# Winograd product pipeline of two attention blocks: deferred tail steps, step order, background sums and scratch slots

A Trainium2 kernel in Tile, reviewed for correctness before it was run.

## The reference

~~~python
import numpy as np
import jax
import jax.numpy as jnp
def _softmax(x, axis=-1):
    return jax.nn.softmax(x, axis=axis)
def _gelu(x):
    return jax.nn.gelu(x, approximate=True)
def _silu(x):
    return jax.nn.silu(x)
def _sigmoid(x):
    return jax.nn.sigmoid(x)
def _layernorm(x, axis=-1, eps=1e-5):
    m = jnp.mean(x, axis=axis, keepdims=True)
    v = jnp.var(x, axis=axis, keepdims=True)
    return (x - m) / jnp.sqrt(v + eps)
def _scatter_add(tgt, idx, src, axis=0):
    return tgt.at[idx].add(src)
def _segment_sum(src, seg, n):
    return jax.ops.segment_sum(src, seg, n)
kernel_name = 'mk_conv_seq_d2_conv_nchw512_f4ee38'
def setup_inputs(seed: int = 0):
    np.random.seed(seed)
    _w = jnp.asarray
    def _rec_inputs():
        import jax
        import jax.numpy as jnp
        _gk = jax.random.key(seed)
        x = -0.0002928 + 1 * jax.random.normal(jax.random.fold_in(_gk, 1), (8, 512, 32, 32), jnp.float32)
        return x
    x = _rec_inputs()
    def _L0_conv_setup():
        import jax, jax.numpy as jnp
        import numpy as np
        GROUPS = 32
        EPS = 1e-05
        NUM_HEADS = 8
        def group_norm(x, weight, bias):
            B, C, H, W = x.shape
            xg = x.reshape(B, GROUPS, C // GROUPS, H, W)
            mean = jnp.mean(xg, axis=(2, 3, 4), keepdims=True)
            var = jnp.var(xg, axis=(2, 3, 4), keepdims=True)
            xn = ((xg - mean) * jax.lax.rsqrt(var + EPS)).reshape(B, C, H, W)
            return xn * weight[None, :, None, None] + bias[None, :, None, None]
        key = jax.random.key(seed)
        ks = jax.random.split(key, 5)
        B, C, H, W = (8, 512, 32, 32)
        x = jax.random.normal(ks[0], (B, C, H, W), dtype=jnp.float32)
        gn_weight = jnp.ones((C,), dtype=jnp.float32)
        gn_bias = jnp.zeros((C,), dtype=jnp.float32)
        w_qkv = jax.random.normal(ks[1], (3 * C, C), dtype=jnp.float32) * (1.0 / np.sqrt(C))
        b_qkv = jax.random.normal(ks[2], (3 * C,), dtype=jnp.float32) * 0.02
        w_proj = jax.random.normal(ks[3], (C, C), dtype=jnp.float32) * (1.0 / np.sqrt(C))
        b_proj = jax.random.normal(ks[4], (C,), dtype=jnp.float32) * 0.02
        return {'x': x, 'gn_weight': gn_weight, 'gn_bias': gn_bias, 'w_qkv': w_qkv, 'b_qkv': b_qkv, 'w_proj': w_proj, 'b_proj': b_proj}
    _L0_conv_all = _L0_conv_setup()
    _L0_conv_in = {k: v for k, v in _L0_conv_all.items() if k in ('gn_weight', 'gn_bias', 'w_qkv', 'b_qkv', 'w_proj', 'b_proj', )}
    del _L0_conv_all
    def _L1_conv_setup():
        import jax, jax.numpy as jnp
        import numpy as np
        EPS = 1e-05
        GROUPS = 8
        def group_norm(x, gamma, beta, groups=GROUPS, eps=EPS):
            b, c, h, w = x.shape
            xg = x.reshape(b, groups, c // groups, h, w)
            mu = xg.mean(axis=(2, 3, 4), keepdims=True)
            var = xg.var(axis=(2, 3, 4), keepdims=True)
            xn = ((xg - mu) * jax.lax.rsqrt(var + eps)).reshape(b, c, h, w)
            return xn * gamma[None, :, None, None] + beta[None, :, None, None]
        def conv1x1(x, w, bias):
            return jnp.einsum('oc,bchw->bohw', w, x) + bias[None, :, None, None]
        key = jax.random.key(seed)
        ks = jax.random.split(key, 10)
        B, C, H, W = (32, 512, 32, 32)
        s = 1.0 / np.sqrt(C)
        inp = {'x': jax.random.normal(ks[0], (B, C, H, W), jnp.float32), 'gamma': jnp.ones((C,), jnp.float32), 'beta': jnp.zeros((C,), jnp.float32), 'q_w': jax.random.normal(ks[1], (C, C), jnp.float32) * s, 'q_b': jnp.zeros((C,), jnp.float32), 'k_w': jax.random.normal(ks[2], (C, C), jnp.float32) * s, 'k_b': jnp.zeros((C,), jnp.float32), 'v_w': jax.random.normal(ks[3], (C, C), jnp.float32) * s, 'v_b': jnp.zeros((C,), jnp.float32), 'p_w': jax.random.normal(ks[4], (C, C), jnp.float32) * s, 'p_b': jnp.zeros((C,), jnp.float32)}
        return inp
    _L1_conv_all = _L1_conv_setup()
    _L1_conv_in = {k: v for k, v in _L1_conv_all.items() if k in ('gamma', 'beta', 'q_w', 'q_b', 'k_w', 'k_b', 'v_w', 'v_b', 'p_w', 'p_b', )}
    del _L1_conv_all
    return {
        "x": x,
        "L0_conv_gn_weight": _L0_conv_in["gn_weight"],
        "L0_conv_gn_bias": _L0_conv_in["gn_bias"],
        "L0_conv_w_qkv": _L0_conv_in["w_qkv"],
        "L0_conv_b_qkv": _L0_conv_in["b_qkv"],
        "L0_conv_w_proj": _L0_conv_in["w_proj"],
        "L0_conv_b_proj": _L0_conv_in["b_proj"],
        "L1_conv_gamma": _L1_conv_in["gamma"],
        "L1_conv_beta": _L1_conv_in["beta"],
        "L1_conv_q_w": _L1_conv_in["q_w"],
        "L1_conv_q_b": _L1_conv_in["q_b"],
        "L1_conv_k_w": _L1_conv_in["k_w"],
        "L1_conv_k_b": _L1_conv_in["k_b"],
        "L1_conv_v_w": _L1_conv_in["v_w"],
        "L1_conv_v_b": _L1_conv_in["v_b"],
        "L1_conv_p_w": _L1_conv_in["p_w"],
        "L1_conv_p_b": _L1_conv_in["p_b"],
    }
def reference(x, L0_conv_gn_weight, L0_conv_gn_bias, L0_conv_w_qkv, L0_conv_b_qkv, L0_conv_w_proj, L0_conv_b_proj, L1_conv_gamma, L1_conv_beta, L1_conv_q_w, L1_conv_q_b, L1_conv_k_w, L1_conv_k_b, L1_conv_v_w, L1_conv_v_b, L1_conv_p_w, L1_conv_p_b):
    import jax
    import jax.numpy as jnp
    def _L0_conv_ref(x, gn_weight, gn_bias, w_qkv, b_qkv, w_proj, b_proj):
        import jax, jax.numpy as jnp
        import numpy as np
        GROUPS = 32
        EPS = 1e-05
        NUM_HEADS = 8
        def group_norm(x, weight, bias):
            B, C, H, W = x.shape
            xg = x.reshape(B, GROUPS, C // GROUPS, H, W)
            mean = jnp.mean(xg, axis=(2, 3, 4), keepdims=True)
            var = jnp.var(xg, axis=(2, 3, 4), keepdims=True)
            xn = ((xg - mean) * jax.lax.rsqrt(var + EPS)).reshape(B, C, H, W)
            return xn * weight[None, :, None, None] + bias[None, :, None, None]
        B, C, H, W = x.shape
        T = H * W
        nh = NUM_HEADS
        h = group_norm(x, gn_weight, gn_bias)
        qkv = jnp.einsum('oc,bct->bot', w_qkv, h.reshape(B, C, T)) + b_qkv[None, :, None]
        qkv = qkv.reshape(B * nh, 3 * C // nh, T)
        ch = C // nh
        q, k, v = (qkv[:, :ch], qkv[:, ch:2 * ch], qkv[:, 2 * ch:])
        scale = 1.0 / np.sqrt(np.sqrt(ch))
        weight = jnp.einsum('bct,bcs->bts', q * scale, k * scale)
        weight = jax.nn.softmax(weight.astype(jnp.float32), axis=-1).astype(weight.dtype)
        a = jnp.einsum('bts,bcs->bct', weight, v)
        a = a.reshape(B, C, T)
        out = jnp.einsum('oc,bct->bot', w_proj, a) + b_proj[None, :, None]
        return x + out.reshape(B, C, H, W)
    def _L1_conv_ref(x, gamma, beta, q_w, q_b, k_w, k_b, v_w, v_b, p_w, p_b):
        import jax, jax.numpy as jnp
        import numpy as np
        EPS = 1e-05
        GROUPS = 8
        def group_norm(x, gamma, beta, groups=GROUPS, eps=EPS):
            b, c, h, w = x.shape
            xg = x.reshape(b, groups, c // groups, h, w)
            mu = xg.mean(axis=(2, 3, 4), keepdims=True)
            var = xg.var(axis=(2, 3, 4), keepdims=True)
            xn = ((xg - mu) * jax.lax.rsqrt(var + eps)).reshape(b, c, h, w)
            return xn * gamma[None, :, None, None] + beta[None, :, None, None]
        def conv1x1(x, w, bias):
            return jnp.einsum('oc,bchw->bohw', w, x) + bias[None, :, None, None]
        b, c, h, w = x.shape
        xn = group_norm(x, gamma, beta)
        q = conv1x1(xn, q_w, q_b).reshape(b, c, h * w).transpose(0, 2, 1)
        k = conv1x1(xn, k_w, k_b).reshape(b, c, h * w)
        v = conv1x1(xn, v_w, v_b).reshape(b, c, h * w).transpose(0, 2, 1)
        scale = 1.0 / jnp.sqrt(jnp.asarray(c, x.dtype))
        attn = jax.nn.softmax(jnp.einsum('bqc,bck->bqk', q, k) * scale, axis=-1)
        out = jnp.einsum('bqk,bkc->bqc', attn, v).transpose(0, 2, 1).reshape(b, c, h, w)
        return x + conv1x1(out, p_w, p_b)
    def _gn(v, G=32, eps=1e-5):
        B_, C_, H_, W_ = v.shape
        g = v.reshape(B_, G, C_ // G, H_, W_)
        m = jnp.mean(g, axis=(2, 3, 4), keepdims=True)
        s = jnp.var(g, axis=(2, 3, 4), keepdims=True)
        return ((g - m) / jnp.sqrt(s + eps)).reshape(v.shape)
    def _ln_c(v, eps=1e-6):
        m = jnp.mean(v, axis=1, keepdims=True)
        s = jnp.var(v, axis=1, keepdims=True)
        return (v - m) / jnp.sqrt(s + eps)
    def _ln_t(v, eps=1e-5):
        m = jnp.mean(v, axis=-1, keepdims=True)
        s = jnp.var(v, axis=-1, keepdims=True)
        return (v - m) / jnp.sqrt(s + eps)
    def _to_tokens(v):
        B_, C_, H_, W_ = v.shape
        return v.reshape(B_, C_, H_ * W_).transpose(0, 2, 1)
    def _from_tokens(t, like):
        B_, C_, H_, W_ = like.shape
        return t.transpose(0, 2, 1).reshape(B_, C_, H_, W_)
    x = _L0_conv_ref(x, L0_conv_gn_weight, L0_conv_gn_bias, L0_conv_w_qkv, L0_conv_b_qkv, L0_conv_w_proj, L0_conv_b_proj)
    x = _L1_conv_ref(x, L1_conv_gamma, L1_conv_beta, L1_conv_q_w, L1_conv_q_b, L1_conv_k_w, L1_conv_k_b, L1_conv_v_w, L1_conv_v_b, L1_conv_p_w, L1_conv_p_b)
    return x
~~~

## The kernel before

This version deadlocked:

~~~text
DeadlockException: Deadlock detected!
Tile t0_k0_0_484 (needed by I-485, InstTensorCopy from kernel.py::173) is waiting for a slot of tag 't0' of pool 'upool' (bufs=1); all of that tag's slots are held by t0_q0_0_425.
If the tiles on a line above must be live at the same time, raise bufs= for their tag or give some of them another tag.
  line 745, in kernel: with tile.TileContext(nc) as tc:
~~~

~~~python
from contextlib import ExitStack
import concourse.bass as bass
import concourse.tile as tile
from concourse import mybir
from concourse.bass import ds, ts
from concourse.masks import make_identity
from concourse._compat import with_exitstack
F32 = mybir.dt.float32
I32 = mybir.dt.int32
AF = mybir.ActivationFunctionType
ALU = mybir.AluOpType
AX = mybir.AxisListType
P = 128
EPS = 1e-5
NBIG = 33
RECIPROCALS_MIN, RECIPROCALS_MAX = 1e-20, 1e20
PARAMS = ["gn_w0", "gn_b0", "bq0", "bk0", "bv0", "bp0", "gn_w1", "gn_b1", "bq1", "bk1", "bv1", "bp1"]
@with_exitstack
def two_attention_blocks_kernel(
    ctx: ExitStack,
    tc: tile.TileContext,
    x: bass.AP,
    w: bass.AP,
    params: bass.AP,
    gmat: bass.AP,
    out: bass.AP,
):
    nc = tc.nc
    B, C, T = x.shape
    KC = C // P
    HT = T // 2
    NS = T // P
    const = ctx.enter_context(tc.tile_pool(name="const", bufs=1))
    small = ctx.enter_context(tc.tile_pool(name="small", bufs=3))
    par = const.tile([P, 4 * len(PARAMS)], F32, name="par")
    nc.scalar.dma_start(par, params)
    gm = const.tile([P, 2, P], F32, name="gm")
    nc.scalar.dma_start(gm, gmat.rearrange("l p m -> p l m"))
    ident = const.tile([P, P], F32, name="ident")
    make_identity(nc, ident)
    ones = const.tile([P, P], F32, name="ones")
    nc.vector.memset(ones, 1.0)
    mhalf = const.tile([P, KC], F32, name="mhalf")
    nc.vector.memset(mhalf, -0.5)
    low_recs = const.tile([P, 2, P], F32, name="low_recs")
    nc.vector.memset(low_recs, 1.0)
    all_recs = const.tile([P, 2, P], F32, name="all_recs")
    nc.gpsimd.memset(all_recs, 0.0)
    def matmul(*args, **kw):
        tc.keep_in_program_order(nc.tensor.matmul(*args, **kw))
    def transpose(*args):
        tc.keep_in_program_order(nc.tensor.transpose(*args))
    def pcols(name):
        i = 4 * PARAMS.index(name)
        return par[:, i : i + 4]
    def pcol(name, c):
        return pcols(name)[:, c : c + 1]
    ubias = const.tile([P, KC], F32, name="ubias")
    obias = [const.tile([P, KC], F32, name=f"obias{i}") for i in range(2)]
    dram = ctx.enter_context(tc.tile_pool(name="dram", bufs=1, space=bass.MemoryType.DRAM))
    products = {n: dram.tile([C, C], F32, name=f"product_{n}") for n in "mz"}
    weights = {"q": w[0], "k": w[1], "v": w[2], "p": w[3], **products}
    class GroupNorm:
        def __init__(self, layer, uid):
            self.layer, self.uid = layer, uid
            self.mv = small.tile([P, KC, 2], F32, tag="mv", name=f"mv_{uid}")
            self.st = [None] * KC
        def half_stats(self, c, half, xh):
            if self.st[c] is None:
                self.st[c] = small.tile([P, 2, 6], F32, tag="bnst", bufs=4, name=f"bnst_{self.uid}_{c}")
            nc.vector.bn_stats(self.st[c][:, half, :], xh)
        def end_stats(self, c):
            nc.vector.bn_aggr(self.mv[:, c, :], self.st[c])
        def stats(self, c, xt):
            for i in range(2):
                self.half_stats(c, i, xt[:, ts(i, HT)])
            self.end_stats(c)
        def group_mean(self, ps):
            mean, var = self.mv[:, :, 0], self.mv[:, :, 1]
            matmul(ps, gm[:, self.layer, :], mean, start=True, stop=True)
            self.gmean = small.tile([P, KC], F32, tag="gmean", name=f"gmean_{self.uid}")
            nc.vector.tensor_copy(self.gmean, ps)
            d = small.tile([P, KC], F32, tag="d", name=f"d_{self.uid}")
            nc.vector.tensor_sub(d, mean, self.gmean)
            d2 = small.tile([P, KC], F32, tag="d2", name=f"d2_{self.uid}")
            nc.vector.tensor_mul(d2, d, d)
            self.dv = small.tile([P, KC], F32, tag="dv", name=f"dv_{self.uid}")
            nc.vector.tensor_add(self.dv, d2, var)
        def affine(self, ps):
            matmul(ps, gm[:, self.layer, :], self.dv, start=True, stop=True)
            ve = small.tile([P, KC], F32, tag="ve", name=f"ve_{self.uid}")
            nc.vector.tensor_scalar(ve, ps, EPS, None, ALU.add)
            rstd = small.tile([P, KC], F32, tag="rstd", name=f"rstd_{self.uid}")
            nc.gpsimd.tensor_tensor(rstd, ve, mhalf, ALU.pow)
            self.s = small.tile([P, KC], F32, tag="s", name=f"s_{self.uid}")
            nc.vector.tensor_mul(self.s, rstd, pcols(f"gn_w{self.layer}"))
            ms = small.tile([P, KC], F32, tag="ms", name=f"ms_{self.uid}")
            nc.vector.tensor_mul(ms, self.gmean, self.s)
            self.b = small.tile([P, KC], F32, tag="b", name=f"b_{self.uid}")
            nc.vector.tensor_sub(self.b, pcols(f"gn_b{self.layer}"), ms)
        def apply(self, engine, dst, src, c):
            s, b = self.s[:, c : c + 1], self.b[:, c : c + 1]
            if engine is nc.scalar:
                nc.scalar.activation(dst, src, AF.Identity, bias=b, scale=s)
            else:
                engine.tensor_scalar(dst, src, s, b, ALU.mult, ALU.add)
    def left_sums(lo, hi, s124, add, sub):
        n = len(lo)
        s1, s2, s4 = ([f(j) for j in range(n)] for f in s124)
        a11, a21, a12, a22 = [l[0] for l in lo], [l[1] for l in lo], [h[0] for h in hi], [h[1] for h in hi]
        steps = [lambda j=j: add(s1[j], a21[j], a22[j]) for j in range(n)]
        steps += [lambda j=j: sub(s2[j], s1[j], a11[j]) for j in range(n)]
        steps += [lambda j=j: sub(a21[j], a11[j], a21[j]) for j in range(n)]
        steps += [lambda j=j: sub(s4[j], a12[j], s2[j]) for j in range(n)]
        return {1: a11, 2: a12, 3: s4, 4: a22, 5: s1, 6: s2, 7: a21}, steps
    def right_sums(lo, hi, t124, sub):
        n = len(lo)
        t1, t2, t4 = ([f(j) for j in range(n)] for f in t124)
        b11, b12, b21, b22 = [l[0] for l in lo], [l[1] for l in lo], [h[0] for h in hi], [h[1] for h in hi]
        steps = []
        for j in range(n):
            steps.append(lambda j=j: sub(t1[j], b12[j], b11[j]))
            steps.append(lambda j=j: sub(t2[j], b22[j], t1[j]))
            steps.append(lambda j=j: sub(b12[j], b22[j], b12[j]))
            steps.append(lambda j=j: sub(t4[j], b21[j], t2[j]))
        return {1: b11, 2: b21, 3: b22, 4: t4, 5: t1, 6: t2, 7: b12}, steps
    def main_path(ctx):
        big = ctx.enter_context(tc.tile_pool(name="big", bufs=NBIG))
        wpool = ctx.enter_context(tc.tile_pool(name="wpool", bufs=3))
        upool = ctx.enter_context(tc.tile_pool(name="upool", bufs=1))
        rpool = ctx.enter_context(tc.tile_pool(name="rpool", bufs=2))
        rowpool = ctx.enter_context(tc.tile_pool(name="rows", bufs=3, space=bass.MemoryType.DRAM))
        spool = ctx.enter_context(tc.tile_pool(name="spill", bufs=2, space=bass.MemoryType.DRAM))
        ps_sc = ctx.enter_context(tc.tile_pool(name="ps_sc", bufs=3, space=bass.MemoryType.PSUM))
        ps_acc = ctx.enter_context(tc.tile_pool(name="ps_acc", bufs=2, space=bass.MemoryType.PSUM))
        def big_tile(name, shape=(P, T)):
            return big.tile(list(shape), F32, tag="big", name=name)
        def pair_tile(name):
            return big_tile(name, (P, 2, HT))
        def acc_tile(name):
            return ps_acc.tile([P, HT], F32, tag="acc", name=name)
        def sc_tile(name):
            return ps_sc.tile([P, 2, HT], F32, tag="sc", name=name)
        def load_x(b, c, what):
            t = big_tile(f"{what}_{b}_{c}")
            nc.sync.dma_start(t, x[b, c * P : (c + 1) * P, :])
            return t
        background = []
        def run_background(n):
            for _ in range(min(n, len(background))):
                background.pop(0)()
        tail = []
        def finish():
            while tail:
                tail.pop(0)()
        def wino(uid, mm, done, hooks=(), after=(), back=2):
            hooks = list(hooks)
            ps, t1, u2, u3 = {}, {}, {}, {}
            bank = {1: "a", 2: "a", 6: "b", 7: "b", 4: "b", 5: "c", 3: "c"}
            def u_tile(what, i):
                return upool.tile([P, HT], F32, tag=f"{what}{i}", name=f"{what}{i}_{uid}")
            def upper(t, i, what):
                t[i] = u_tile(what, i)
                nc.vector.tensor_add(t[i], ps["b"][:, i, :], t1[i])
            def step(p):
                start = bank[p] not in ps
                if start:
                    ps[bank[p]] = sc_tile(f"ps{bank[p]}_{uid}")
                for i in range(2):
                    mm(p, i, ps[bank[p]][:, i, :], start)
                    if p == 1:
                        t1[i] = u_tile("t", i)
                        nc.scalar.copy(t1[i], ps["a"][:, i, :])
                    elif p == 2:
                        done(i, 0, 0, ps["a"][:, i, :], None)
                    elif p == 6:
                        upper(u2, i, "u")
                    elif p == 7:
                        upper(u3, i, "w")
                        done(i, 1, 1, ps["c"][:, i, :], u3[i])
                    elif p == 4:
                        done(i, 1, 0, ps["b"][:, i, :], t1[i])
                    elif p == 3:
                        done(i, 0, 1, ps["c"][:, i, :], u2[i])
                run_background(back)
                for f in hooks.pop(0) if hooks else ():
                    f()
            step(1)
            finish()
            for p in (6, 2, 5, 7):
                step(p)
            tail.extend([lambda: step(4), lambda: step(3), *after])
        wdram = {n: dram.tile([P, 7, 2, C // 2], F32, name=f"sums_{n}") for n in weights}
        def weight_factors(t):
            return {p: t[:, p - 1, :, :] for p in range(1, 8)}
        def prepare(n):
            t = wpool.tile([P, 7, 2, C // 2], F32, tag="w", name=f"prepare_{n}")
            half = lambda kh, mh: weights[n][ts(kh, C // 2), ts(mh, C // 2)].rearrange("(k p) m -> p k m", p=P)
            f = weight_factors(t)
            for p, kh, mh in ((1, 0, 0), (7, 0, 1), (4, 1, 1), (2, 1, 0)):
                nc.sync.dma_start(f[p], half(kh, mh))
            _, steps = left_sums(
                [(f[1], f[7])], [(f[2], f[4])], (lambda j: f[5], lambda j: f[6], lambda j: f[3]),
                nc.vector.tensor_add, nc.vector.tensor_sub,
            )
            return t, steps
        def keep(n, t):
            nc.sync.dma_start(wdram[n], t)
        uses = []
        for b in range(B):
            uses += ["v", "p", "q", "k", "m", "z"] if b + 1 < B else ["p", "m", "z"]
        loaded = []
        def load_weight():
            if uses:
                n = uses.pop(0)
                t = wpool.tile([P, 7, 2, C // 2], F32, tag="w", name=f"w_{n}_{len(uses)}")
                nc.sync.dma_start(t, wdram[n])
                loaded.append((n, t))
        def weight(n):
            name, t = loaded.pop(0)
            assert name == n
            return weight_factors(t)
        def image_factors(h, uid):
            tiles = [pair_tile(f"t{i}_{uid}") for i in (1, 2, 4)]
            halves = lambda t: (t[:, :HT], t[:, HT:])
            return right_sums(
                [halves(t) for t in h[:2]], [halves(t) for t in h[2:]],
                [lambda j, t=t: t[:, j, :] for t in tiles], nc.vector.tensor_sub,
            )
        def by_channel(wf, hf, uid, done, **kw):
            def mm(p, i, ps, start):
                for k in range(2):
                    matmul(ps, wf[p][:, k, ts(i, P)], hf[p][k], start=start and k == 0, stop=k == 1, skip_group_check=True)
            wino(uid, mm, done, **kw)
        def by_token(wf, hf, name, **kw):
            out = [big_tile(f"{name}_{j}", (P, 2, C)) for j in range(NS // 2)]
            def mm(p, i, ps, start):
                for jj in range(2):
                    for k in range(2):
                        matmul(
                            ps[:, ts(jj, C // 2)], hf[p][k][:, ts(2 * i + jj, P)], wf[p][:, k, :],
                            start=start and (jj, k) == (0, 0), stop=(jj, k) == (1, 1), skip_group_check=True,
                        )
            def done(i, r, c, ps, u):
                dst = out[2 * c + i][:, :, ts(r, C // 2)]
                src = ps.rearrange("p (a b) -> p a b", a=2)
                if u is None:
                    nc.scalar.copy(dst, src)
                else:
                    nc.vector.tensor_add(dst, src, u.rearrange("p (a b) -> p a b", a=2))
            wino(name, mm, done, **kw)
            return out
        def biased(out, bias):
            def done(i, r, c, ps, u):
                oc = 2 * r + i
                dst = out[oc][:, ts(c, HT)]
                if u is None:
                    nc.scalar.activation(dst, ps, AF.Identity, bias=bias[:, oc : oc + 1])
                else:
                    nc.vector.scalar_tensor_tensor(dst, ps, bias[:, oc : oc + 1], u, ALU.add, ALU.add)
            return done
        def channel_tiles(name):
            return [big_tile(f"{name}_{c}") for c in range(KC)]
        def conv(wf, hf, bias, name, **kw):
            out = channel_tiles(name)
            by_channel(wf, hf, name, biased(out, bias), **kw)
            return out
        def reciprocals(total, uid, across):
            sums = acc_tile(f"sums_{uid}")[:, : 2 * P].rearrange("p (a b) -> p a b", a=2)
            for i in range(4):
                matmul(sums[ts(i, 32), :, :], ones[:, :32], total[:, :, ts(i, P)], start=True, stop=True)
            rc = rpool.tile([P, 2, P], F32, tag="rc", name=f"rc_{uid}")
            nc.vector.reciprocal(rc, sums)
            nc.vector.tensor_tensor(low_recs, low_recs, rc, ALU.min)
            nc.gpsimd.tensor_tensor(all_recs, all_recs, rc, ALU.add)
            rows = rowpool.tile([2, 4, P], F32, tag="rows", name=f"rows_{uid}")
            nc.sync.dma_start(rows.rearrange("j i n -> i j n"), rc[0:P:32, :, :])
            if across:
                r = pair_tile(f"r_{uid}")
                for j in range(2):
                    row = rows[j : j + 1].rearrange("j i n -> j (i n)")
                    nc.sync.dma_start(r[:, j, :], row.to_broadcast([P, HT]))
            else:
                r = rpool.tile([P, HT], F32, tag="r", name=f"r_{uid}")
                for j in range(2):
                    row = rows[j : j + 1].rearrange("j i n -> j (i n)")
                    nc.sync.dma_start(r[ts(j, 64), :], row.to_broadcast([64, HT]))
            return r
        def attention0(b, q, k, v, extra):
            a = channel_tiles(f"a0_{b}")
            scaled = None
            for hp in range(KC):
                for tb in range(2):
                    uid = f"0_{b}_{hp}_{tb}"
                    total = pair_tile(f"sum_{uid}")
                    es = []
                    for s in range(NS):
                        sc = sc_tile(f"sc_{uid}_{s}")
                        for j in range(2):
                            matmul(
                                sc[:, j, :], k[hp][ts(j, 64), ts(s, P)], q[hp][ts(j, 64), ts(tb, HT)],
                                start=True, stop=True,
                            )
                        e = pair_tile(f"e_{uid}_{s}")
                        nc.scalar.activation(e, sc, AF.Exp, scale=(C // 8) ** -0.5)
                        if s == 1:
                            nc.vector.tensor_add(total, es[0], e)
                        elif s > 1:
                            nc.vector.tensor_add(total, total, e)
                        es.append(e)
                    for f in extra.pop(0) if extra else ():
                        f()
                    if scaled:
                        scaled()
                    av = acc_tile(f"av_{uid}")
                    for s in range(NS):
                        for j in range(2):
                            matmul(
                                av[ts(j, 64), :], v[s // 2][:, s % 2, hp * P + j * 64 : hp * P + (j + 1) * 64],
                                es[s][:, j, :], start=(s == 0), stop=(s == NS - 1),
                            )
                    for f in extra.pop(0) if extra else ():
                        f()
                    r = reciprocals(total, uid, False)
                    def scaled(hp=hp, tb=tb, av=av, r=r):
                        nc.vector.tensor_mul(a[hp][:, ts(tb, HT)], av, r)
            assert not extra
            return a, scaled
        def scores1(b, gf, hf, uid):
            e = [big_tile(f"e_{uid}_{s}") for s in range(NS)]
            total = pair_tile(f"sum_{uid}")
            flat = total.rearrange("p a b -> p (a b)")
            scale = C**-0.5
            tiles = {}
            halves = lambda t: (t[:, :HT], t[:, HT:])
            ef = {p: [] for p in range(1, 8)}
            for j in range(2):
                def mm(p, i, ps, start):
                    for k in range(2):
                        matmul(
                            ps, hf[p][k][:, ts(2 * j + i, P)], gf[p][k], start=start and k == 0, stop=k == 1, skip_group_check=True
                        )
                def done(i, r, c, ps, u):
                    s = 4 * c + 2 * j + i
                    dst = e[s][:, ts(r, HT)]
                    if u is None:
                        nc.scalar.activation(dst, ps, AF.Exp, scale=scale)
                    else:
                        nc.vector.tensor_add(dst, ps, u)
                        nc.scalar.activation(dst, dst, AF.Exp, scale=scale)
                    if (r, c) == (1, 0):
                        if s == 0:
                            background.append(lambda: nc.gpsimd.tensor_copy(flat, e[0]))
                        else:
                            background.append(lambda: nc.vector.tensor_add(flat, flat, e[s]))
                    elif (r, c) == (0, 1):
                        background.append(lambda: nc.vector.tensor_add(flat, flat, e[s]))
                        if i == 1:
                            t = [pair_tile(f"t{n}_{uid}_{j}") for n in (1, 2, 4)]
                            fs, steps = right_sums(
                                [halves(e[2 * j + n]) for n in range(2)], [halves(e[4 + 2 * j + n]) for n in range(2)],
                                [lambda n, t=t: t[:, n, :] for t in t], nc.vector.tensor_sub,
                            )
                            for p in fs:
                                ef[p] += fs[p]
                            background.extend(steps)
                wino(f"sc_{uid}_{j}", mm, done)
            return e, total, ef
        def values1(b, zf, ef, r, xt, uid, hooks):
            def mm(p, i, ps, start):
                for k in range(4):
                    matmul(
                        ps, zf[p][k // 2][:, k % 2, ts(i, P)], ef[p][k], start=start and k == 0, stop=k == 3, skip_group_check=True
                    )
            def done(i, row, c, ps, u):
                oc = 2 * row + i
                o = upool.tile([P, HT], F32, tag="o", bufs=2, name=f"o_{uid}_{oc}_{c}")
                if u is None:
                    nc.vector.tensor_mul(o, ps, r[:, c, :])
                else:
                    nc.vector.tensor_add(o, ps, u)
                    nc.vector.tensor_mul(o, o, r[:, c, :])
                xh = xt[oc][:, ts(c, HT)]
                nc.vector.scalar_tensor_tensor(xh, o, obias[1][:, oc : oc + 1], xh, ALU.add, ALU.add)
                nc.sync.dma_start(out[b, oc * P : (oc + 1) * P, ts(c, HT)], xh)
            wino(f"av_{uid}", mm, done, hooks=hooks)
        def raw(n, i):
            ts_ = [pair_tile(f"raw{n}_{h}") for h in range(2)]
            for h in range(2):
                nc.sync.dma_start(ts_[h], w[i, ts(h, C // 2), :].rearrange("(kc p) o -> p kc o", p=P))
            return [ts_[kc // 2][:, kc % 2, :] for kc in range(KC)]
        def natural(wt, nm):
            ts_ = [pair_tile(f"nat{nm}_{h}") for h in range(2)]
            t = [ts_[o // 2][:, o % 2, :] for o in range(KC)]
            for o in range(KC):
                pt = acc_tile(f"tr_w{nm}_{o}")
                for kc in range(KC):
                    transpose(pt[:, ts(kc, P)], wt[kc][:, ts(o, P)], ident)
                if o % 2 == 0:
                    nc.vector.tensor_copy(t[o], pt)
                else:
                    nc.scalar.copy(t[o], pt)
            return t
        def product(lhs, rhs, nm):
            ts_ = [pair_tile(f"prod{nm}_{h}") for h in range(2)]
            for ic in range(KC):
                ps = acc_tile(f"ps_w{nm}_{ic}")
                for kc in range(KC):
                    matmul(ps, lhs[kc][:, ts(ic, P)], rhs[kc], start=(kc == 0), stop=(kc == KC - 1))
                nc.scalar.copy(ts_[ic // 2][:, ic % 2, :], ps)
            for h in range(2):
                nc.sync.dma_start(products[nm][ts(h, C // 2), :].rearrange("(kc p) o -> p kc o", p=P), ts_[h])
        def bias_product(dst, lhs, vec, add, nm):
            for oc in range(KC):
                ps = acc_tile(f"ps_b{nm}_{oc}")
                for kc in range(KC):
                    matmul(
                        ps[:, 0:1], lhs[kc][:, ts(oc, P)], pcol(vec, kc), start=(kc == 0), stop=(kc == KC - 1)
                    )
                if add is None:
                    nc.vector.tensor_copy(dst[:, oc : oc + 1], ps[:, 0:1])
                else:
                    nc.vector.tensor_add(dst[:, oc : oc + 1], ps[:, 0:1], pcol(add, oc))
        def prologue():
            raw_k = raw("k", 5)
            raw_q = raw("q", 4)
            h0 = [load_x(0, c, "h0") for c in range(KC)]
            first = {n: prepare(n) for n in "vqk"}
            wk = natural(raw_k, "k")
            wq = natural(raw_q, "q")
            norm = GroupNorm(0, "0_0")
            for c in range(KC):
                norm.stats(c, h0[c])
            product(wq, wk, "m")
            norm.group_mean(acc_tile("gmean_0_0")[:, :KC])
            bias_product(ubias, wk, "bq1", None, "u")
            norm.affine(acc_tile("gvar_0_0")[:, :KC])
            for c in range(KC):
                norm.apply(nc.scalar if c % 2 else nc.gpsimd, h0[c], h0[c], c)
            raw_v = raw("v", 6)
            raw_p = raw("p", 7)
            hf, steps = image_factors(h0, "h0_0")
            for n in "vqk":
                background.extend(first[n][1][:2])
                if n == "v":
                    background.extend(steps)
                background.extend(first[n][1][2:])
            v = by_token(weight_factors(first["v"][0]), hf, "v0_0", back=6)
            finish()
            run_background(len(background))
            for n in "vqk":
                keep(n, first[n][0])
            x1 = [load_x(1, c, "x1") for c in range(KC)] if B > 1 else []
            norm1 = GroupNorm(0, "0_1")
            background.extend(lambda c=c: norm1.stats(c, x1[c]) for c in range(len(x1)))
            q = conv(weight_factors(first["q"][0]), hf, pcols("bq0"), "q0_0")
            k = conv(weight_factors(first["k"][0]), hf, pcols("bk0"), "k0_0")
            finish()
            norm1.group_mean(acc_tile("gmean_0_1")[:, :KC])
            product(natural(raw_v, "v"), raw_p, "z")
            norm1.affine(acc_tile("gvar_0_1")[:, :KC])
            bias_product(obias[1], raw_p, "bv1", "bp1", "o")
            bias_product(obias[0], raw("p0", 3), "bv0", "bp0", "o0")
            later = []
            for n in "pmz":
                t, steps = prepare(n)
                later.append(steps)
                later.append([lambda n=n, t=t: keep(n, t), load_weight])
            return v, q, k, norm1, later
        v, q, k, norm0, later = prologue()
        for b in range(B):
            more = b + 1 < B
            extra = [[] for _ in range(2 * 2 * KC)]
            for i, fs in enumerate(later):
                extra[i] += fs
            later = []
            if more:
                h0 = [load_x(b + 1, c, "h0") for c in range(KC)]
                hf0, steps = image_factors(h0, f"h0_{b + 1}")
                for c in range(KC):
                    extra[2 + c].append(lambda c=c: norm0.apply(nc.scalar, h0[c], h0[c], c))
                for i, f in enumerate(steps):
                    extra[8 + i].append(f)
            a, scaled = attention0(b, q, k, v, extra)
            xt = [load_x(b, c, "x") for c in range(KC)]
            af, steps = image_factors(a, f"a_{b}")
            ends = [[], [scaled, lambda: background.extend(steps)]]
            spill = None
            if more:
                spill = spool.tile([3, KC, P, T], F32, tag="spill", name=f"spill_{b}")
                def store(i, tiles):
                    for c in range(KC):
                        nc.sync.dma_start(spill[i, c], tiles[c].rearrange("p a b -> p (a b)") if i == 2 else tiles[c])
                vn = by_token(
                    weight("v"), hf0, f"v0_{b + 1}", hooks=ends, after=[load_weight, lambda: store(2, vn)]
                )
            else:
                for f in sum(ends, []):
                    f()
                run_background(len(background))
            norm1 = GroupNorm(1, f"1_{b}")
            def residual(i, r, c, ps, u):
                oc = 2 * r + i
                xh = xt[oc][:, ts(c, HT)]
                nc.vector.scalar_tensor_tensor(xh, ps, obias[0][:, oc : oc + 1], xh, ALU.add, ALU.add)
                if u is not None:
                    nc.vector.tensor_add(xh, xh, u)
                background.append(lambda: norm1.half_stats(oc, c, xh))
                if c == 1 - r:
                    background.append(lambda: norm1.end_stats(oc))
            by_channel(weight("p"), af, f"p_{b}", residual, after=[load_weight])
            h1 = channel_tiles(f"h1_{b}")
            hf1, steps1 = image_factors(h1, f"h1_{b}")
            mean = lambda: norm1.group_mean(acc_tile(f"gmean_1_{b}")[:, :KC])
            affine = lambda: norm1.affine(acc_tile(f"gvar_1_{b}")[:, :KC])
            def normed():
                for c in range(KC):
                    norm1.apply((nc.scalar, nc.gpsimd)[c % 2] if more else (nc.scalar, nc.vector)[c % 2], h1[c], xt[c], c)
            if more:
                all_background = lambda: run_background(len(background))
                hooks = [[], [all_background], [mean], [affine], [normed, lambda: background.extend(steps1)]]
                qn = conv(
                    weight("q"), hf0, pcols("bq0"), f"q0_{b + 1}", hooks=hooks,
                    after=[load_weight, lambda: store(0, qn)],
                )
                kn = conv(
                    weight("k"), hf0, pcols("bk0"), f"k0_{b + 1}", after=[load_weight, lambda: store(1, kn)]
                )
                run_background(len(background))
            else:
                finish()
                run_background(len(background))
                mean()
                affine()
                normed()
                background.extend(steps1)
                run_background(len(background))
            g = conv(weight("m"), hf1, ubias, f"g1_{b}", after=[load_weight])
            stiles = [pair_tile(f"sg{i}_{b}") for i in (1, 2, 4)]
            halves = lambda t: (t[:, :HT], t[:, HT:])
            gf, steps = left_sums(
                [halves(t) for t in g[:2]], [halves(t) for t in g[2:]],
                [lambda j, t=t: t[:, j, :] for t in stiles], nc.vector.tensor_add, nc.vector.tensor_sub,
            )
            background.extend(steps)
            e, total, ef = scores1(b, gf, hf1, f"1_{b}")
            if b + 2 < B:
                norm0 = GroupNorm(0, f"0_{b + 2}")
                for c in range(KC):
                    def ahead(c=c, b=b):
                        norm0.stats(c, load_x(b + 2, c, "ahead"))
                    background.append(ahead)
            state = {}
            def sums():
                state["r"] = reciprocals(total, f"1_{b}", True)
            z = by_token(weight("z"), hf1, f"z1_{b}", hooks=[[], [], [], [], [sums]], back=3, after=[load_weight])
            run_background(len(background))
            if b + 2 < B:
                norm0.group_mean(acc_tile(f"gmean_0_{b + 2}")[:, :KC])
            stiles = [big_tile(f"sz{i}_{b}", (P, 2, 2, C // 2)) for i in (1, 2, 4)]
            halves = lambda t: (t[:, :, : C // 2], t[:, :, C // 2 :])
            zf, steps = left_sums(
                [halves(t) for t in z[:2]], [halves(t) for t in z[2:]],
                [lambda j, t=t: t[:, j, :, :] for t in stiles], nc.vector.tensor_add, nc.vector.tensor_sub,
            )
            background.extend(steps)
            hooks = [[] for _ in range(7)]
            if b + 2 < B:
                hooks[0].append(lambda: norm0.affine(acc_tile(f"gvar_0_{b + 2}")[:, :KC]))
            if more:
                q, k, v = ([None] * KC for _ in range(3))
                def fetch(i, c):
                    t = (pair_tile if i == 2 else big_tile)(f"{'qkv'[i]}0_{b + 1}_{c}_again")
                    nc.sync.dma_start(t.rearrange("p a b -> p (a b)") if i == 2 else t, spill[i, c])
                    (q, k, v)[i][c] = t
                order = [(0, 0), (1, 0)] + [(2, c) for c in range(KC)] + [(i, c) for c in range(1, KC) for i in range(2)]
                for n, (i, c) in enumerate(order):
                    hooks[(2, 4, 5, 6)[n // 3]].append(lambda i=i, c=c: fetch(i, c))
            values1(b, zf, ef, state["r"], xt, f"1_{b}", hooks)
            finish()
        good = small.tile([P, 2], F32, tag="good", name="good")
        for i, (t, op, limit, within) in enumerate(
            ((low_recs, ALU.min, RECIPROCALS_MIN, ALU.is_ge), (all_recs, ALU.add, RECIPROCALS_MAX, ALU.is_le))
        ):
            extreme = small.tile([P, 1], F32, tag="extreme", name=f"extreme{i}")
            nc.vector.tensor_reduce(extreme, t, AX.XY, op)
            nc.vector.tensor_scalar(good[:, i : i + 1], extreme, limit, None, within)
        both = small.tile([P, 1], F32, tag="both", name="both")
        nc.vector.tensor_mul(both, good[:, 0:1], good[:, 1:2])
        ps = acc_tile("ps_good")
        matmul(ps[0:1, 0:1], both, ones[:, 0:1], start=True, stop=True)
        nc.vector.tensor_scalar(flag, ps[0:1, 0:1], -1.0, float(P), ALU.mult, ALU.add)
    def general_path(b, ctx):
        imgs = ctx.enter_context(tc.tile_pool(name="gimg", bufs=1))
        qkpool = ctx.enter_context(tc.tile_pool(name="gqka", bufs=1))
        work = ctx.enter_context(tc.tile_pool(name="gwork", bufs=2))
        ps_sc = ctx.enter_context(tc.tile_pool(name="gps_sc", bufs=2, space=bass.MemoryType.PSUM))
        ps_acc = ctx.enter_context(tc.tile_pool(name="gps_acc", bufs=2, space=bass.MemoryType.PSUM))
        wpool = ctx.enter_context(tc.tile_pool(name="gw", bufs=2))
        def weight(n):
            t = wpool.tile([P, KC, C], F32, tag="w", name=f"g_w_{n}")
            nc.sync.dma_start(t, weights[n].rearrange("(kc p) o -> p kc o", p=P))
            return t
        def acc_tile(name):
            return ps_acc.tile([P, HT], F32, tag="acc", name=name)
        def normed(layer, xt):
            norm = GroupNorm(layer, f"general_{layer}")
            for c in range(KC):
                norm.stats(c, xt[c])
            norm.group_mean(acc_tile(f"g_gmean_{layer}")[:, :KC])
            norm.affine(acc_tile(f"g_gvar_{layer}")[:, :KC])
            h = [imgs.tile([P, T], F32, tag=f"h{c}", name=f"g_h{layer}_{c}") for c in range(KC)]
            for c in range(KC):
                norm.apply(nc.vector, h[c], xt[c], c)
            return h
        def by_channel(wt, h, biases, name):
            t = [qkpool.tile([P, T], F32, tag=f"{name}{oc}", name=f"g_{name}_{oc}") for oc in range(KC)]
            for oc in range(KC):
                for th in range(2):
                    ps = acc_tile(f"g_ps_{name}_{oc}_{th}")
                    for kc in range(KC):
                        nc.tensor.matmul(
                            ps, wt[:, kc, ts(oc, P)], h[kc][:, ts(th, HT)], start=(kc == 0), stop=(kc == KC - 1)
                        )
                    nc.vector.tensor_scalar(t[oc][:, ts(th, HT)], ps, biases[:, oc : oc + 1], None, ALU.add)
            return t
        def by_token(wt, h, name):
            t = qkpool.tile([P, NS, C], F32, tag="v", name=f"g_{name}")
            for s in range(NS):
                ps = acc_tile(f"g_ps_{name}_{s}")
                for kc in range(KC):
                    nc.tensor.matmul(ps, h[kc][:, ts(s, P)], wt[:, kc, :], start=(kc == 0), stop=(kc == KC - 1))
                nc.vector.tensor_copy(t[:, s, :], ps)
            return t
        def softmax_transposed(score, scale, uid):
            sc = ps_sc.tile([P, T], F32, tag="sc", name=f"g_sc_{uid}")
            for sh in range(2):
                score(sc[:, ts(sh, HT)], sh)
            top = work.tile([P, 1], F32, tag="top", name=f"g_top_{uid}")
            nc.vector.tensor_reduce(top, sc, AX.X, ALU.max)
            ntop = work.tile([P, 1], F32, tag="ntop", name=f"g_ntop_{uid}")
            nc.vector.tensor_scalar(ntop, top, -scale, None, ALU.mult)
            e = work.tile([P, T], F32, tag="e", name=f"g_e_{uid}")
            rsum = work.tile([P, 1], F32, tag="rsum", name=f"g_rsum_{uid}")
            nc.scalar.activation(e, sc, AF.Exp, bias=ntop, scale=scale, accum_out=rsum)
            rinv = work.tile([P, 1], F32, tag="rinv", name=f"g_rinv_{uid}")
            nc.vector.reciprocal(rinv, rsum)
            nc.vector.tensor_scalar(e, e, rinv, None, ALU.mult)
            eT = work.tile([P, NS, P], F32, tag="eT", name=f"g_eT_{uid}")
            for g in range(NS // 4):
                pt = acc_tile(f"g_tr_{uid}_{g}")
                for j in range(4):
                    nc.tensor.transpose(pt[:, ts(j, P)], e[:, ts(4 * g + j, P)], ident)
                nc.vector.tensor_copy(eT[:, ts(g, 4), :], pt.rearrange("p (a b) -> p a b", a=4))
            return eT
        xt = [imgs.tile([P, T], F32, tag=f"x{c}", name=f"g_x_{c}") for c in range(KC)]
        for c in range(KC):
            nc.sync.dma_start(xt[c], x[ds(b, 1), c * P : (c + 1) * P, :].rearrange("b p t -> (b p) t"))
        h = normed(0, xt)
        q = by_channel(weight("q"), h, pcols("bq0"), "q")
        k = by_channel(weight("k"), h, pcols("bk0"), "k")
        v = by_token(weight("v"), h, "v0")
        a = [qkpool.tile([P, T], F32, tag=f"a{c}", name=f"g_a_{c}") for c in range(KC)]
        for hp in range(KC):
            for t in range(NS):
                ps = acc_tile(f"g_av0_{hp}_{t}")
                for j in range(2):
                    rows = slice(j * 64, (j + 1) * 64)
                    def score(dst, sh, rows=rows):
                        nc.tensor.matmul(dst, q[hp][rows, ts(t, P)], k[hp][rows, ts(sh, HT)], start=True, stop=True)
                    eT = softmax_transposed(score, (C // 8) ** -0.5, f"0_{hp}_{t}_{j}")
                    for s in range(NS):
                        nc.tensor.matmul(
                            ps[rows, :P], v[:, s, hp * P + j * 64 : hp * P + (j + 1) * 64], eT[:, s, :],
                            start=(s == 0), stop=(s == NS - 1),
                        )
                nc.vector.tensor_copy(a[hp][:, ts(t, P)], ps[:, :P])
        wp = weight("p")
        for oc in range(KC):
            for th in range(2):
                ps = acc_tile(f"g_ps_p_{oc}_{th}")
                for kc in range(KC):
                    nc.tensor.matmul(
                        ps, wp[:, kc, ts(oc, P)], a[kc][:, ts(th, HT)], start=(kc == 0), stop=(kc == KC - 1)
                    )
                xh = xt[oc][:, ts(th, HT)]
                nc.vector.scalar_tensor_tensor(xh, ps, obias[0][:, oc : oc + 1], xh, ALU.add, ALU.add)
        h = normed(1, xt)
        g = by_channel(weight("m"), h, ubias, "q")
        z = by_token(weight("z"), h, "z1")
        for t in range(NS):
            def score(dst, sh):
                for kc in range(KC):
                    nc.tensor.matmul(
                        dst, g[kc][:, ts(t, P)], h[kc][:, ts(sh, HT)], start=(kc == 0), stop=(kc == KC - 1)
                    )
            eT = softmax_transposed(score, C**-0.5, f"1_{t}")
            for c in range(KC):
                ps = acc_tile(f"g_av1_{t}_{c}")
                for s in range(NS):
                    nc.tensor.matmul(
                        ps[:, :P], z[:, s, ts(c, P)], eT[:, s, :], start=(s == 0), stop=(s == NS - 1)
                    )
                xq = xt[c][:, ts(t, P)]
                nc.vector.scalar_tensor_tensor(xq, ps[:, :P], obias[1][:, c : c + 1], xq, ALU.add, ALU.add)
        for c in range(KC):
            nc.sync.dma_start(out[ds(b, 1), c * P : (c + 1) * P, :].rearrange("b p t -> (b p) t"), xt[c])
    flag = const.tile([1, 1], I32, name="flag")
    with ExitStack() as main_ctx:
        main_path(main_ctx)
    failed = nc.values_load(flag[0:1, 0:1], min_val=0, max_val=P)
    with tc.If(failed > 0):
        with tc.For_i(0, B, 1) as b, ExitStack() as general_ctx:
            general_path(b, general_ctx)
def kernel(**inputs):
    import numpy as np
    import concourse.bacc as bacc
    from concourse.bass_utils import run_bass_kernel_spmd
    x = np.asarray(inputs["x"])
    B, C, H, W = x.shape
    NH, KC = 8, C // P
    w0 = np.asarray(inputs["L0_conv_w_qkv"]).reshape(NH, 3, C // NH, C).transpose(1, 3, 0, 2).reshape(3, C, C)
    b0 = np.asarray(inputs["L0_conv_b_qkv"]).reshape(NH, 3, C // NH).transpose(1, 0, 2).reshape(3, C)
    rest = [np.asarray(inputs[n]).T for n in ("L0_conv_w_proj", "L1_conv_q_w", "L1_conv_k_w", "L1_conv_v_w", "L1_conv_p_w")]
    w = np.ascontiguousarray(np.stack([w0[0], w0[1], w0[2], *rest]))
    vecs = [
        inputs["L0_conv_gn_weight"], inputs["L0_conv_gn_bias"], b0[0], b0[1], b0[2], inputs["L0_conv_b_proj"],
        inputs["L1_conv_gamma"], inputs["L1_conv_beta"], inputs["L1_conv_q_b"], inputs["L1_conv_k_b"],
        inputs["L1_conv_v_b"], inputs["L1_conv_p_b"],
    ]
    params = np.ascontiguousarray(np.concatenate([np.asarray(v).reshape(KC, P).T for v in vecs], axis=1))
    gmat = np.zeros((2, P, P), np.float32)
    for i, n in enumerate((C // 32, C // 8)):
        for g in range(P // n):
            gmat[i, g * n : (g + 1) * n, g * n : (g + 1) * n] = 1.0 / n
    arrays = {
        "in_x": np.ascontiguousarray(x.reshape(B, C, H * W)),
        "in_w": w,
        "in_params": params,
        "in_gmat": gmat,
    }
    nc = bacc.Bacc("TRN2", target_bir_lowering=False, num_devices=1)
    args = [nc.dram_tensor(n, a.shape, mybir.dt.from_np(a.dtype), kind="ExternalInput").ap() for n, a in arrays.items()]
    args.append(nc.dram_tensor("out", (B, C, H * W), F32, kind="ExternalOutput").ap())
    with tile.TileContext(nc) as tc:
        two_attention_blocks_kernel(tc, *args)
    r = run_bass_kernel_spmd(nc, [arrays], core_ids=[0])
    return np.asarray(r.results[0]["out"]).reshape(B, C, H, W)
~~~

## The change

Each large product is one level of Strassen-Winograd, whose last two steps are deferred until after the first step of the next product so that TensorE always has work. The change gives the copied first product (`t0`, `t1`) two slots, because it now outlives the start of the next product, and pays for them with one tile of the `big` pool. It also lets a product choose its step order through `middle`. The operand sums of `g` and `z` are queued only once their producer's tail has run, and each half of the layer-1 scores gets its own closure.

~~~diff
--- before.py
+++ after.py
@@ -11,9 +11,9 @@
 ALU = mybir.AluOpType
 AX = mybir.AxisListType
 P = 128
 EPS = 1e-5
-NBIG = 33
+NBIG = 32
 RECIPROCALS_MIN, RECIPROCALS_MAX = 1e-20, 1e20
 PARAMS = ["gn_w0", "gn_b0", "bq0", "bk0", "bv0", "bp0", "gn_w1", "gn_b1", "bq1", "bk1", "bv1", "bp1"]
 @with_exitstack
 def two_attention_blocks_kernel(
@@ -116,14 +116,12 @@
     def right_sums(lo, hi, t124, sub):
         n = len(lo)
         t1, t2, t4 = ([f(j) for j in range(n)] for f in t124)
         b11, b12, b21, b22 = [l[0] for l in lo], [l[1] for l in lo], [h[0] for h in hi], [h[1] for h in hi]
-        steps = []
-        for j in range(n):
-            steps.append(lambda j=j: sub(t1[j], b12[j], b11[j]))
-            steps.append(lambda j=j: sub(t2[j], b22[j], t1[j]))
-            steps.append(lambda j=j: sub(b12[j], b22[j], b12[j]))
-            steps.append(lambda j=j: sub(t4[j], b21[j], t2[j]))
+        steps = [lambda j=j: sub(t1[j], b12[j], b11[j]) for j in range(n)]
+        steps += [lambda j=j: sub(t2[j], b22[j], t1[j]) for j in range(n)]
+        steps += [lambda j=j: sub(b12[j], b22[j], b12[j]) for j in range(n)]
+        steps += [lambda j=j: sub(t4[j], b21[j], t2[j]) for j in range(n)]
         return {1: b11, 2: b21, 3: b22, 4: t4, 5: t1, 6: t2, 7: b12}, steps
     def main_path(ctx):
         big = ctx.enter_context(tc.tile_pool(name="big", bufs=NBIG))
         wpool = ctx.enter_context(tc.tile_pool(name="wpool", bufs=3))
@@ -152,14 +150,14 @@
         tail = []
         def finish():
             while tail:
                 tail.pop(0)()
-        def wino(uid, mm, done, hooks=(), after=(), back=2):
+        def wino(uid, mm, done, middle=(6, 2, 5, 7), hooks=(), after=(), back=2):
             hooks = list(hooks)
             ps, t1, u2, u3 = {}, {}, {}, {}
             bank = {1: "a", 2: "a", 6: "b", 7: "b", 4: "b", 5: "c", 3: "c"}
             def u_tile(what, i):
-                return upool.tile([P, HT], F32, tag=f"{what}{i}", name=f"{what}{i}_{uid}")
+                return upool.tile([P, HT], F32, tag=f"{what}{i}", bufs=2 if what == "t" else 1, name=f"{what}{i}_{uid}")
             def upper(t, i, what):
                 t[i] = u_tile(what, i)
                 nc.vector.tensor_add(t[i], ps["b"][:, i, :], t1[i])
             def step(p):
@@ -186,9 +184,9 @@
                 for f in hooks.pop(0) if hooks else ():
                     f()
             step(1)
             finish()
-            for p in (6, 2, 5, 7):
+            for p in middle:
                 step(p)
             tail.extend([lambda: step(4), lambda: step(3), *after])
         wdram = {n: dram.tile([P, 7, 2, C // 2], F32, name=f"sums_{n}") for n in weights}
         def weight_factors(t):
@@ -330,12 +328,11 @@
             e = [big_tile(f"e_{uid}_{s}") for s in range(NS)]
             total = pair_tile(f"sum_{uid}")
             flat = total.rearrange("p a b -> p (a b)")
             scale = C**-0.5
-            tiles = {}
             halves = lambda t: (t[:, :HT], t[:, HT:])
             ef = {p: [] for p in range(1, 8)}
-            for j in range(2):
+            def part(j):
                 def mm(p, i, ps, start):
                     for k in range(2):
                         matmul(
                             ps, hf[p][k][:, ts(2 * j + i, P)], gf[p][k], start=start and k == 0, stop=k == 1, skip_group_check=True
@@ -363,9 +360,11 @@
                             )
                             for p in fs:
                                 ef[p] += fs[p]
                             background.extend(steps)
-                wino(f"sc_{uid}_{j}", mm, done)
+                wino(f"sc_{uid}_{j}", mm, done, middle=(6, 2, 5, 7) if j else (2, 5, 6, 7))
+            for j in range(2):
+                part(j)
             return e, total, ef
         def values1(b, zf, ef, r, xt, uid, hooks):
             def mm(p, i, ps, start):
                 for k in range(4):
@@ -382,9 +381,9 @@
                     nc.vector.tensor_mul(o, o, r[:, c, :])
                 xh = xt[oc][:, ts(c, HT)]
                 nc.vector.scalar_tensor_tensor(xh, o, obias[1][:, oc : oc + 1], xh, ALU.add, ALU.add)
                 nc.sync.dma_start(out[b, oc * P : (oc + 1) * P, ts(c, HT)], xh)
-            wino(f"av_{uid}", mm, done, hooks=hooks)
+            wino(f"av_{uid}", mm, done, middle=(2, 5, 6, 7), hooks=hooks, back=4)
         def raw(n, i):
             ts_ = [pair_tile(f"raw{n}_{h}") for h in range(2)]
             for h in range(2):
                 nc.sync.dma_start(ts_[h], w[i, ts(h, C // 2), :].rearrange("(kc p) o -> p kc o", p=P))
@@ -430,8 +429,10 @@
             wq = natural(raw_q, "q")
             norm = GroupNorm(0, "0_0")
             for c in range(KC):
                 norm.stats(c, h0[c])
+            for f in first["v"][1]:
+                f()
             product(wq, wk, "m")
             norm.group_mean(acc_tile("gmean_0_0")[:, :KC])
             bias_product(ubias, wk, "bq1", None, "u")
             norm.affine(acc_tile("gvar_0_0")[:, :KC])
@@ -439,14 +440,12 @@
                 norm.apply(nc.scalar if c % 2 else nc.gpsimd, h0[c], h0[c], c)
             raw_v = raw("v", 6)
             raw_p = raw("p", 7)
             hf, steps = image_factors(h0, "h0_0")
-            for n in "vqk":
-                background.extend(first[n][1][:2])
-                if n == "v":
-                    background.extend(steps)
-                background.extend(first[n][1][2:])
-            v = by_token(weight_factors(first["v"][0]), hf, "v0_0", back=6)
+            background.extend(steps)
+            for n in "qk":
+                background.extend(first[n][1])
+            v = by_token(weight_factors(first["v"][0]), hf, "v0_0", middle=(2, 5, 6, 7), back=4)
             finish()
             run_background(len(background))
             for n in "vqk":
                 keep(n, first[n][0])
@@ -534,16 +533,17 @@
                 affine()
                 normed()
                 background.extend(steps1)
                 run_background(len(background))
-            g = conv(weight("m"), hf1, ubias, f"g1_{b}", after=[load_weight])
+            g = conv(
+                weight("m"), hf1, ubias, f"g1_{b}", after=[load_weight, lambda: background.extend(gsteps)]
+            )
             stiles = [pair_tile(f"sg{i}_{b}") for i in (1, 2, 4)]
             halves = lambda t: (t[:, :HT], t[:, HT:])
-            gf, steps = left_sums(
+            gf, gsteps = left_sums(
                 [halves(t) for t in g[:2]], [halves(t) for t in g[2:]],
                 [lambda j, t=t: t[:, j, :] for t in stiles], nc.vector.tensor_add, nc.vector.tensor_sub,
             )
-            background.extend(steps)
             e, total, ef = scores1(b, gf, hf1, f"1_{b}")
             if b + 2 < B:
                 norm0 = GroupNorm(0, f"0_{b + 2}")
                 for c in range(KC):
@@ -552,19 +552,20 @@
                     background.append(ahead)
             state = {}
             def sums():
                 state["r"] = reciprocals(total, f"1_{b}", True)
-            z = by_token(weight("z"), hf1, f"z1_{b}", hooks=[[], [], [], [], [sums]], back=3, after=[load_weight])
+            z = by_token(
+                weight("z"), hf1, f"z1_{b}", hooks=[[], [], [], [], [sums]], back=3, after=[load_weight, lambda: background.extend(zsteps)],
+            )
             run_background(len(background))
             if b + 2 < B:
                 norm0.group_mean(acc_tile(f"gmean_0_{b + 2}")[:, :KC])
             stiles = [big_tile(f"sz{i}_{b}", (P, 2, 2, C // 2)) for i in (1, 2, 4)]
             halves = lambda t: (t[:, :, : C // 2], t[:, :, C // 2 :])
-            zf, steps = left_sums(
+            zf, zsteps = left_sums(
                 [halves(t) for t in z[:2]], [halves(t) for t in z[2:]],
                 [lambda j, t=t: t[:, j, :, :] for t in stiles], nc.vector.tensor_add, nc.vector.tensor_sub,
             )
-            background.extend(steps)
             hooks = [[] for _ in range(7)]
             if b + 2 < B:
                 hooks[0].append(lambda: norm0.affine(acc_tile(f"gvar_0_{b + 2}")[:, :KC]))
             if more:
~~~

## The check

The check is the build for the chip, then a run in the instruction-level simulator with its race detector on. The run must end, and the outputs must be finite and agree with the reference within bounds. The ways it can end:

A. it passes
B. a data race: two accesses to the same memory (SBUF, PSUM or DRAM) that nothing orders, a PSUM bank conflict among them
C. a semaphore race: a wait that different increments can meet, or an increment or clear that is not ordered with a wait and can change what the wait sees
D. deadlock or hang: instructions wait on each other for ever, whether the build finds the cycle, the simulator stops, or the run times out
E. NaN or inf turns up in an output or on the way
F. wrong values: finite, but they differ from the reference by more than the check allows
G. a read of memory that was never written or still holds another tile's data, or an access out of bounds
H. the build refuses the kernel: no space, an operand or instruction that the hardware rules do not allow, or a check of the builder such as low-precision accumulation
I. the chip stops the program with an error

## The review, before the run

**Scratch slots in `upool`.** `t1[i]` is written in `step(1)` and last read in `step(4)`, which sits in `tail` and runs in the next product's `finish()`, after that product's own `step(1)`. Two are live at once, and `bufs=2 if what == "t" else 1` supplies two. A third never overlaps, since `finish()` empties the tail before `middle`. `u2` lives from step 6 to the deferred step 3. The next `u2` comes after `finish()`, so one slot suffices. `u3` lives only inside step 7.

**PSUM.** `ps_sc` is 3 × 2 banks and `ps_acc` 2 × 1, eight in total. At a handover the old `b` and `c` and the new `a` are live, which makes three. The old `a` is finished by step 2. The order (2, 5, 6, 7) opens `c` before `b`. Step 6 still precedes 7 and 4, and step 5 precedes the step-7 read of `ps["c"]`. `start` follows first use of the bank, so accumulation stays right. In `by_token` only (jj, k) = (0, 0) starts; the second half-bank finds clear bits and overwrites, as the Trainium skill's PSUM page describes.

**`big`, now 32.** Counted in program order:
- Attention 0 stays near 26: q, k, v and h0 take 16, plus `total`, eight `es` and the first `a`.
- `vn` needs 22: a 4, h0 with sums 7, xt 4, vn 4, sums of a 3.
- At the end of `scores1` there are 26: xt 4, h1 with sums 7, g with sums 3, e 8, `total` 1, first-half sums 3.
- `ahead` adds one tile at a time, giving 27. The deferred scores steps 4 and 3 then free the last three of g before the second three sums and the four z tiles. That returns to at most 27, `r` included.
- `values1` peaks near 26 while it fetches q, k and v.

Tiles of a tag are allocated in code order, so feasibility in program order rules out a slot deadlock. The margin is five slots. This is the place that deserves the least trust.

**SBUF space.** Two more 2 KiB `t` slots and one fewer 4 KiB `big` tile leave the total unchanged, about 207 kB per partition.

**Sums against their uses.**
- Prologue v: its weight sums run up front. The image sums run four after step 1 (t1, t2) and four after step 2 (b12, t4), before steps 5, 6, 7 and 4.
- `gsteps` are queued after g's steps 4 and 3 have written the remaining quarters. Step 2 of the scores reads `a12`, written by g's step 4. The pairs s1, s2, a21 and s4 run after steps 2, 5, 6 and 7, each just before its use. The queue holds nothing else then: the j=0 step-2 and step-7 callbacks append nothing.
- `zsteps` with `back=4`: s1 and s2 after step 2, a21 and s4 after step 5. `a12` of z is written by z's deferred step 3, before `values1` step 2.
- Sums of a: six run inside `vn` and two after p's step 1, before p's step 6.
- In `z`, even with four `ahead` entries first, the last `flat` add runs after step 6, and `sums` is the step-7 hook. The adds precede the in-place `b12` subtraction in the FIFO.

**Closures.** `part(j)` binds `j` for the deferred steps. `vn`, `qn`, `kn`, `gsteps` and `zsteps` are assigned before the tails that name them run. `residual` sees its own `norm1` and `xt`, because its tail runs inside the same trip.

**Weights.** Three slots. The `uses` order matches the `weight(n)` calls, including the last trip's p, m, z. Each reload is in the tail, after the last read of the old weight.

**Other slots.** `bnst` needs 4 of 4. `acc` holds `av` plus `sums`, 2 of 2. `r` holds at most 2.

**Numerics.** Winograd signs check: `t4` is negated, and C21 = P1+P6+P7+P4. All data are fp32. Unnormalised exponentials are guarded by `flag`. Cross-engine ordering comes from the tile tracker; no manual semaphores appear.

Chances: A 0.78, B 0.02, C 0.01, D 0.09, E 0.01, F 0.04, G 0.02, H 0.02, I 0.01.

Forecast: A

## The result

The version passed the check. It also gave the right result on a Trainium2 chip.

## Why

The evidence covers two versions. The earlier version stopped at build with a slot deadlock on tag `t0`. The changed version built, ran in the simulator with the race detector on, matched the reference, and gave the right result on a Trainium2 chip.

**The deadlock.**
- In code order the holder `t0_q0_0` comes first, written by `nc.scalar.copy(t1[i], ps["a"][:, i, :])` in step 1 of the q product.
- The waiter `t0_k0_0` comes next, written in step 1 of the k product.
- The holder's last read comes third, in q's step 4: `done(i, 1, 0, ps["b"][:, i, :], t1[i])`. That step sits in `tail` and runs in k's `finish()`.
- With one slot, the waiter's write needed a release that the code emits only afterwards.

`bufs=2 if what == "t" else 1` holds both tiles. A third cannot appear, because `finish()` empties the tail before the `middle` steps. `u2` needs one slot: its last read is the deferred step 3, and the next `u2` is written after `finish()`.

**Sums of unfinished operands.** The earlier code queued the sums of `g` and `z` right after their products returned. The consumer's `step(1)` runs two queued steps before `finish()`, and the first computes `s1` from `a21` and `a22`. For `g`, `a21` is written by the deferred step 3; for `z`, by the deferred step 4. By the code, that order would have read halves not yet written; this was not run, since the build stopped first. Now `lambda: background.extend(gsteps)` and the same for `zsteps` stand last in the producer's tail.

**Step order against the queue.** The sums of `g` are eight entries, run two per step: `s1` after step 2, `s2` after 5, `a21` after 6, `s4` after 7. Step 5 uses `s1`, 6 uses `s2`, 7 uses `a21`, 3 uses `s4`. With (6, 2, 5, 7), step 6 would come before `s2`, so the code needs `middle=(2, 5, 6, 7)` there. `values1` and the prologue's v follow the same order with `back=4`.

**Late binding.** The old `for j in range(2)` body put closures over `j` into the tail. The first half's steps 4 and 3 would have run with `j` equal to 1, on the wrong token tiles. `part(j)` fixes the value per call. The old form was not run this far.

**Softmax sums.** On a trip with four `ahead` entries, step 1 of z runs three. Scores step 4 then adds two and runs two. Step 3 adds ten and runs two, leaving one `flat` add and the eight operand-sum steps, two of which subtract in place. The add is emitted in z's step 6, before `sums` in step 7 and before the in-place subtraction.

**`big`.** In code order the peak is 27 tiles of 32, while `ahead` loads beside the score operands. When `r` joins z the count is 26, since `total` has had its last read by then. In code order 26 slots would fall one short; not run.

**PSUM.** At a handover the live `sc` tiles are old b, old c and new a: three of three. `start` follows the first use of a bank, so every later step accumulates as meant.

**Not settled.** No run separates the edits. The deadlock message does not show why the scheduler could not bring q's step 4 forward. Nor does any run show whether 33 `big` tiles would still fit beside the added slots.

## On a chip

Little is left open here, since the kernel also gave the right result on a Trainium2 chip. In general the Trainium skill's PSUM page says that has_written bits keep whatever state the previous kernel left; by the code, the first product written to each bank of a `wino` tile passes `start`, so those sums do not depend on that state. Repeated runs and other inputs are not shown.

## The review in hindsight

The forecast of A was right. The step that decided it was setting the life of `t1` against the handover: "Two are live at once, and `bufs=2 if what == "t" else 1` supplies two", closed by the remark that `finish()` empties the tail before `middle`. The counts for `big` (26, then 27 of 32) and the pairing of queued sums with step order closed the next two ways to fail, and the FIFO argument for the last `flat` add holds when counted out.

One real gap is small: the review checks that `gsteps`, `zsteps` and `part(j)` are right as they stand, but does not say that the earlier version had faults in these places, hidden behind its deadlock. Setting the old `background.extend(steps)` against the `run_background(back)` inside `step(1)` would have shown how much more than a slot count the change had to mend.

## What to carry to other kernels

When part of a stage is deferred past the start of the next, recheck everything the deferred part touches: the life of its scratch tiles in slots, the operands it still has to write, and the loop variables its closures read late. A build that stops at a slot deadlock says nothing about faults after it, so trace the rest by hand before counting one more slot as the whole cure. When work is fed from a queue at a fixed number per step, count which entry is emitted before which use; the order of the steps then becomes part of correctness.
